# A change to a kernel

A Trainium2 kernel in raw Bass. Each change is traced through the code before it is run; then its result is given, and at the end why.

## The inputs

From the reference program:

~~~python
kernel_name = 'mk_adaln_ffn_d2_seqx_r8_3f1e5d'
~~~

The reference program's inputs, by name, type and shape:

~~~text
x: float32 [64, 32, 512]
itok_B_78_3631: int32 [64]
itok_B_2_6: int32 [64]
L0_cond_log_dt: float32 [32]
L0_cond_C: float32 [32, 64, 2]
L0_cond_log_A_real: float32 [32, 64]
L0_cond_A_imag: float32 [32, 64]
L0_cond_D: float32 [32]
L0_ffn_w1: float32 [1792, 512]
L0_ffn_w1_scale: float32 [14, 4]
L0_ffn_w3: float32 [1792, 512]
L0_ffn_w3_scale: float32 [14, 4]
L0_ffn_w2: float32 [512, 1792]
L0_ffn_w2_scale: float32 [4, 14]
L1_cond_W_gate: float32 [1376, 512]
L1_cond_W_up: float32 [1376, 512]
L1_cond_W_down: float32 [512, 1376]
L1_cond_A_gate: float32 [1, 16, 16, 512]
L1_cond_B_gate: float32 [1, 16, 1376, 16]
L1_cond_A_up: float32 [1, 16, 16, 512]
L1_cond_B_up: float32 [1, 16, 1376, 16]
L1_cond_A_down: float32 [1, 16, 16, 1376]
L1_cond_B_down: float32 [1, 16, 512, 16]
L1_ffn_W: float32 [512, 512]
L1_ffn_b: float32 [512]
~~~

## The kernel

This version passes the check below. Parts that the changes do not touch are left out, as marked.

~~~python
from contextlib import ExitStack
import numpy as np
import concourse.bass as bass
from concourse import mybir
F32 = mybir.dt.float32
F32R = mybir.dt.float32r
BF16 = mybir.dt.bfloat16
I32 = mybir.dt.int32
ALU = mybir.AluOpType
ACT = mybir.ActivationFunctionType
AX = mybir.AxisListType
P = 128
BATCH, HEADS, L = 64, 32, 512
TOK = BATCH * HEADS
KB = L // P
NT = 4
TT = TOK // NT
HPT = HEADS // NT
# ... lines 19 to 24 left out
GB = P // RANK
NG = BATCH // GB
NSUB = TOK // P
GT = GB * HEADS
NSTATE = 64
NA, NB = 16, 32
KROW = L + P
# ... lines 32 to 44 left out
def build(nc, x_t, par, d_row, length, idx, w0, sc0, w1, tab_a, tab_l, tab_bd, wq, bias, rowbase, out):
    with ExitStack() as top:
        scope = [top]
        def sb(name, shape, dt=F32):
            return scope[0].enter_context(nc.sbuf_tensor(name, shape, dt))
        def sem(name):
            return top.enter_context(nc.semaphore(name))
        krev = [nc.dram_tensor(n, (HEADS, KROW), F32, kind="Internal").ap() for n in ("krev_hi", "krev_lo")]
        kept = [nc.dram_tensor(n, (2, P, 2, TT), F32, kind="Internal").ap() for n in ("kept_hi", "kept_lo")]
        ps_g = top.enter_context(nc.psum_tensor("ps_g", [P, 4, 512], F32))
        ps_d = top.enter_context(nc.psum_tensor("ps_d", [P, 4, 512], F32))
        ps_gu = [ps_g[:, i] for i in range(3)]
        ps_t = ps_g[:, 3]
        halves = (ps_g, ps_d)
        G_BANK, U_BANK = (0, 2), (1, 0)
        with ExitStack() as low_ranks:
            scope[0] = low_ranks
            t_hi = sb("t_hi", [P, 2, TOK], F32R)
            t_lo = sb("t_lo", [P, 2, TOK], F32R)
        scope[0] = top
        with ExitStack() as quantised_values:
            scope[0] = quantised_values
            token_b = sb("token_b", [P, KB, 2 * TOK], BF16)
        scope[0] = top
        acc = sb("acc", [P, KB, TOK])
        a_hi = sb("a_hi", [P, KB, TOK], F32R)
# ... lines 71 to 81 stand in the diff
            e3 = sb("e3", [P, 3, HEADS])
            sm = [sb(f"sm{i}", [P, HEADS]) for i in range(8)]
            nri = sb("nri", [P, 2, HEADS])
            wri = sb("wri", [P, 2, HEADS])
            prod = sb("prod", [P, 2, 2, HEADS])
            pin = sb("pin", [P, 9, HEADS])
# ... lines 88 to 106 stand in the diff
        rows = sb("rows", [P, NG], I32)
        rows_h = sb("rows_h", [P, NG], I32)
        ident_b = sb("ident_b", [P, P], BF16)
        ident_r = sb("ident_r", [P, P], F32R)
        ones = sb("ones", [P, P])
        wsum = sb("wsum", [P, 1])
        wm = sb("wm", [P, 1])
        w_inv = sb("w_inv", [P, 1])
        epsb = sb("epsb", [P, 1])
        w_root = sb("w_root", [P, 1])
        scale0 = sb("scale0", [P, NF0, 12])
        chain = [0]
        pool_chain = [0]
        s_chain = sem("s_chain")
        def by_head(t):
            return t[:].rearrange("p k (h b) -> p k h b", b=BATCH)
        def past(eng, s, n):
            if not (isinstance(n, int) and n == 0):
                eng.wait_ge(s, n)
        def mm3(pe, out_ap, st_hi, st_lo, mv_hi, mv_lo, start, stop, skip=False):
            pe.matmul(out_ap, st_hi, mv_hi, start=start, stop=False, skip_group_check=skip)
            pe.matmul(out_ap, st_hi, mv_lo, start=False, stop=False, skip_group_check=skip)
# ... lines 129 to 135 left out
        s_grid, s_sin, s_theta, s_trig, s_sf, s_kp, s_kh, s_kl, s_kz = (sem(n) for n in (
            "s_grid", "s_sin", "s_theta", "s_trig", "s_sf", "s_kp", "s_kh", "s_kl", "s_kz"))
# ... lines 138 to 141 left out
        s_conv, s_cmul, s_yhi, s_ylo = sem("s_conv"), sem("s_cmul"), sem("s_yhi"), sem("s_ylo")
        s_g, s_u, s_silu, s_mul, s_hh, s_hl, s_d = ([sem(f"{n}{f}") for f in range(2)] for n in (
            "s_g", "s_u", "s_silu", "s_mul", "s_hh", "s_hl", "s_d"))
        z_one, z_five, z_six, z_seed, z_m5, z_add = (sem(n) for n in ("z_one", "z_five", "z_six", "z_seed", "z_m5", "z_add"))
        z_tf, z_th, z_tl, z_kept, z_back = sem("z_tf"), sem("z_th"), sem("z_tl"), sem("z_kept"), sem("z_back")
        z_s = [sem(f"z_s{w}") for w in range(2)]
        s_ev, s_evk, s_x1h, s_x1l = sem("s_ev"), sem("s_evk"), sem("s_x1h"), sem("s_x1l")
        s_wall, s_wsum, e_zx = sem("s_wall"), sem("s_wsum"), sem("e_zx")
        c_a, c_tr, c_ah, c_al, c_tp, c_tm, c_th, c_tl = ([sem(f"{n}{i}") for i in range(2)] for n in (
            "c_a", "c_tr", "c_ah", "c_al", "c_tp", "c_tm", "c_th", "c_tl"))
        r_l, r_lt, r_turn = sem("r_l"), sem("r_lt"), sem("r_turn")
        r_lh = [sem(f"r_lh{i}") for i in range(2)]
        r_bh, r_bl, r_bl0, r_adh, r_adl = sem("r_bh"), sem("r_bl"), sem("r_bl0"), sem("r_adh"), sem("r_adl")
        r_tdm, r_tdh, r_tdl = sem("r_tdm"), sem("r_tdh"), sem("r_tdl")
        r_bd, r_bdh, r_bdl, q_bd = sem("r_bd"), sem("r_bdh"), sem("r_bdl"), sem("q_bd")
        q_td, q_tev = sem("q_td"), sem("q_tev")
        e_b, e_cc, e_qm, e_wp, e_wm, e_wq, e_ss, e_am, e_rt, e_cl, e_qb, e_tp, e_qt = (sem(n) for n in (
            "e_b", "e_cc", "e_qm", "e_wp", "e_wm", "e_wq", "e_ss", "e_am", "e_rt", "e_cl", "e_qb", "e_tp", "e_qt"))
        e_w = [sem(f"e_w{i}") for i in range(2)]
        e_zf, e_xs, e_xt, e_y, e_yb, e_gb, e_op, e_od, e_out = (sem(n) for n in (
            "e_zf", "e_xs", "e_xt", "e_y", "e_yb", "e_gb", "e_op", "e_od", "e_out"))
        ss, am, ra, cc, dq = (sb(n, [P, NSUB]) for n in ("ss", "am", "ra", "cc", "dq"))
        with ExitStack() as layer0:
            scope[0] = layer0
            cmask = sb("cmask", [P, KB, BATCH])
            toep_hi = sb("toep_hi", [P, HPT, L], F32R)
            toep_lo = sb("toep_lo", [P, HPT, L], F32R)
            with ExitStack() as lengths:
                scope[0] = lengths
                len_i = sb("len_i", [P, BATCH], I32)
# ... lines 172 to 178 stand in the diff
            k_f = sb("k_f", [NA, HPT, NB])
            drow = sb("drow", [1, HEADS])
            ixr = sb("ixr", [P, NG], I32)
            rowb = sb("rowb", [P, NG], I32)
# ... lines 183 to 193 stand in the diff
                trig = sb("trig", [P, 2, HPT, 64])
                mag = sb("mag", [P, 2, HPT, NA + NB])
                S = sb("S", [P, 2, HPT, NA])
# ... lines 197 to 214 stand in the diff
        pk = ps_d[0:NA, :, 0:HPT * NB].rearrange("a t (h b) -> a t h b", b=NB)
        a_hi4, a_lo4, acc4 = by_head(a_hi), by_head(a_lo), by_head(acc)
        x1b4 = x1b[:].rearrange("p k (b h) -> p k h b", h=HEADS)
# ... lines 218 to 244 stand in the diff
        zf = acc[:, :, TT:2 * TT]
        td_hi, td_lo = t_lo[:, 0, 0:TT], t_lo[:, 1, 0:TT]
        bd_raw, bd_lo = raw[:, 1, 0:2], raw_r[:, 1, 0:2]
        bd_hi = t_hi[:, :, 0:TT]
        bias_sb = raw[:, 1, 2]
        w_q = raw[:, 0, 0:2].rearrange("p a n -> p (a n)").bitcast(BF16).rearrange("p (k n) -> p k n", n=L)
        w_blk = [raw[:, i, 2] for i in range(2)]
        def q_t(t):
            return token_b[:, 2 * (t % 2):2 * (t % 2) + 2, 2 * TT * (2 + t // 2):2 * TT * (3 + t // 2)]
        def y_bank(s):
            return ps_gu[0] if s >= 4 and s % 2 else ps_gu[2]
        def y_row(s):
            return td[:, Y_SLOT[s] * TT:(Y_SLOT[s] + 1) * TT]
        def q_bank(t, j):
            if t >= 2:
                return (ps_gu[1], ps_t[:])[j].bitcast(BF16)
            return (ps_gu[2], ps_gu[1])[j].bitcast(BF16)
        def tiles(f, m):
            return m if f else m - NT
        def half_rows(t):
            return lr_raw[:, :, t % 2 * 3 * P:t % 2 * 3 * P + 3 * P]
        def v_sub(t, i):
            return v_f[:, i] if t >= 2 else zf[:, i]
        o_rows = out.rearrange("b h n -> (b h) n")
        def x_tile(a, t):
            return a[:, :, t * TT:(t + 1) * TT]
        def x_group(a, g):
            return a[:, :, g * GT:(g + 1) * GT]
# ... lines 273 to 280 left out
        def b_rows(f):
            return lr_raw[:, :, f * 2 * P:(f + 1) * 2 * P]
# ... lines 283 to 287 left out
        def tile_half(a, half, t):
            return a[:, 2 * half:2 * half + 2, t * TT:(t + 1) * TT]
        def w_quarter(f, w, half):
            return raw[:, f, w, half * 2 * P:(half + 1) * 2 * P]
        with nc.Block() as block:
            @block.sync
            def _(sp):
# ... lines 295 to 299 left out
                sp.dma_start(len_i[:], bass.AP(tensor=length.tensor, offset=0, ap=[[0, P], [1, BATCH]])).then_inc(s_len, 16)
                sp.dma_start(scale0[:].rearrange("p f c -> p (f c)"),
                             bass.AP(tensor=sc0.tensor, offset=0, ap=[[0, P], [1, NF0 * 12]])).then_inc(s_sc0, 16)
                for f in range(2):
                    sp.dma_start(raw[:, f].rearrange("p a n -> p (a n)"), w0[f]).then_inc(s_raw0[f], 16)
                sp.wait_ge(s_grid, 1)
                for i in range(2):
                    sp.dma_start(krev[i][:, L:KROW], zero[:]).then_inc(s_kz, 16)
                def kernel_rows(t):
                    hs = slice(t * HPT, (t + 1) * HPT)
                    for s_half, half, dst in ((s_kh, k_hi, krev[0]), (s_kl, k_lo, krev[1])):
                        sp.wait_ge(s_half, t)
                        sp.dma_start(dst[hs, 0:L].rearrange("h (a b) -> a h b", b=NB), half[:, t % 2].bitcast(F32)).then_inc(s_kw[t], 16)
                def first_toeplitz():
                    sp.wait_ge(s_kf, 1)
                    sp.dma_start(krev[0][0:HPT, 0:L].rearrange("h (a b) -> a h b", b=NB), k_f[:]).then_inc(s_kw[0], 16)
                    sp.wait_ge(s_kw[0], 16)
                    sp.wait_ge(s_kz, 32)
                    for q in range(4):
                        sp.dma_start(toep_lo[:, 2 * q:2 * q + 2].bitcast(F32),
                                     bass.AP(tensor=krev[0].tensor, offset=2 * q * KROW,
                                             ap=[[1, P], [KROW, 2], [1, L]])).then_inc(s_T[q], 16)
                def toeplitz(t):
                    sp.wait_ge(s_kw[t], 32)
                    for q in range(4):
                        sp.wait_ge(s_conv, 4 * (t - 1) + q + 1)
                        for i, dst in enumerate((toep_hi, toep_lo)):
                            sp.dma_start(dst[:, 2 * q:2 * q + 2].bitcast(F32),
                                         bass.AP(tensor=krev[i].tensor, offset=(t * HPT + 2 * q) * KROW,
                                                 ap=[[1, P], [KROW, 2], [1, L]])).then_inc(s_T[q], 16)
                first_toeplitz()
                sp.dma_start(x_tile(acc, 1), x_tile(x_t, 1)).then_inc(s_x[1], 16)
                kernel_rows(1)
                toeplitz(1)
                for t in range(2, NT):
                    sp.dma_start(x_tile(acc, t), x_tile(x_t, t)).then_inc(s_x[t], 16)
                def weights(c):
                    for f in range(2):
                        sp.wait_ge(s_wlg[f], c)
                        sp.wait_ge(s_wld[f], c)
                    for f in range(2):
                        sp.dma_start(raw[:, f].rearrange("p a n -> p (a n)"),
                                     w0[bass.ds(c * 2 + f, 1)].rearrange("a p n -> p (a n)")).then_inc(s_raw0[f], 16)
                weights(1)
                sp.dma_start(rowb[:], rowbase).then_inc(s_rb, 16)
                with nc.allow_non_contiguous_dma(reason="512 small integers"):
                    for b in range(GB):
                        sp.dma_start(ixr[b * RANK:(b + 1) * RANK, :],
                                     bass.AP(tensor=idx.tensor, offset=b, ap=[[0, RANK], [GB, NG]])).then_inc(s_ix, 16)
# ... lines 349 to 358 stand in the diff
                with sp.Fori(2, NC0) as c:
                    weights(c)
                sp.wait_ge(z_kept, 64)
                for p in range(2):
                    sp.wait_ge(s_u[1], NT * (NC0 - 2) + 2 * p + 2)
                    for a, src in ((a_hi, kept[0]), (a_lo, kept[1])):
                        sp.dma_start(tile_half(a, 0, 2 * p + 1).bitcast(F32), src[p]).then_inc(z_back, 16)
                for f in range(2):
                    sp.wait_ge(s_wlg[f], NC0)
                    sp.wait_ge(s_wld[f], NC0)
                    sp.dma_start(raw[:, f].rearrange("p a n -> p (a n)"), w1[2 - f]).then_inc(s_raw0[f], 16)
                sp.wait_ge(s_wlg[1], NC0 + 1)
                sp.wait_ge(s_wld[1], NC0 + 1)
                sp.dma_start(raw[:, 1].rearrange("p a n -> p (a n)"), w1[3]).then_inc(s_raw0[1], 16)
                with sp.Fori(NC0 + 1, CL) as c:
                    for f in range(2):
                        sp.wait_ge(s_wlg[f], c + f)
                        sp.wait_ge(s_wld[f], c + f)
                        sp.dma_start(raw[:, f].rearrange("p a n -> p (a n)"),
                                     w1[bass.ds(c * 2 + (2 + f - 2 * NC0), 1)].rearrange("a p n -> p (a n)")).then_inc(s_raw0[f], 16)
                for f in range(2):
# ... lines 380 to 386 left out
                sp.dma_start(bias_sb, bass.AP(tensor=bias.tensor, offset=0, ap=[[0, P], [1, L]])).then_inc(e_b, 16)
# ... lines 388 to 392 left out
            def _(pool):
                pool.iota(lgrid[:, 0:2 * NA], [[0, 2], [-NB, NA]], base=NB * (NA - 1), channel_multiplier=0,
                          allow_small_or_imprecise_dtypes=True)
                pool.iota(lgrid[:, 2 * NA:64], [[-1, NB]], base=NB - 1, channel_multiplier=0,
# ... lines 397 to 401 left out
                pool.memset(dm[:], 0.0)
# ... lines 403 to 405 left out
                pool.memset(shift[:, 0:NA], 0.25)
                pool.memset(shift[0:64, 2 * NA:64], 0.25).then_inc(s_plink, 1)
                pool_chain[0] += 1
                pool.iota(pos[:], [[P, KB], [0, BATCH]], base=P - 1, channel_multiplier=-1,
# ... lines 410 to 418 left out
                def magnitudes(t):
                    hs = slice(t * HPT, (t + 1) * HPT)
                    mg = mag[:, t % 2]
                    if t >= 2:
                        pool.wait_ge(s_sf, 3 * (t - 1))
                    pool.memset(mg[:, :, NA - 1:NA], 1.0)
                    link(pool.memset(mg[:, :, NA + NB - 1:NA + NB], 1.0))
                    for e, first, doublings in ((NA + NB, 0, 5), (NA, 5, 4)):
# ... lines 427 to 462 left out
                for g in range(NG):
                    if g >= 2:
                        pool.wait_ge(c_tr[g % 2], g // 2)
                    gather(pool, ar_raw[:, g % 2], tab_a, rows0[:, g:g + 1]).then_inc(c_a[g % 2], 16)
                def step(t):
                    for g in range(2):
                        gather(pool, lr_raw[:, g], tab_l, rows[:, 2 * t + g:2 * t + g + 1]).then_inc(r_l, 16)
# ... lines 470 to 472 left out
                for i in range(2):
                    pool.wait_ge(c_tr[i], NG // 2)
# ... lines 475 to 523 left out
            def _(pe):
                def state_sums(t):
                    pe.wait_ge(s_sf, 3 * (t + 1))
                    pe.matmul(pk[:, t], onehot[:], dm[:, t % 2], start=True, stop=True)
                    for h in range(HPT):
                        last = pe.matmul(pk[:, t, h, :], S[:, t % 2, h, :], Fm[:, t % 2, h, :], start=False, stop=True,
                                         skip_group_check=True)
                    last.then_inc(s_kp, 1)
                def busy_array():
                    pe.wait_ge(s_xh, 1)
                    pe.wait_ge(s_kw[0], 16)
                    for k in range(BUSY):
                        pe.matmul(ps_gu[0], a_hi[:, k % KB, 0:P], a_hi[:, k % KB, 0:TT], start=True, stop=True)
                def conv(t):
                    pe.wait_ge(s_xl, t + 1)
                    for q in range(4):
# ... lines 540 to 553 left out
                        for i in range(2):
                            hh = 2 * q + i
                            for d in range(KB):
                                lags = slice(L - P * (d + 1), L - P * d)
                                h = t * HPT + hh
# ... lines 559 to 562 left out
                def chunk(c, first, last_chunk):
                    for t in range(NT):
                        m = c * NT + t
                        if first:
                            pe.wait_ge(s_ylo, 4 * (t + 1))
# ... lines 568 to 571 left out
                        for f in range(2):
# ... lines 573 to 576 left out
                            for k in range(KB):
                                mv = (a_hi[:, k, t * TT:(t + 1) * TT], a_lo[:, k, t * TT:(t + 1) * TT])
                                last = mm3(pe, ps_gu[G_BANK[f]], gu_hi[:, f, 0, k], gu_lo[:, f, 0, k], *mv,
# ... lines 580 to 585 left out
                            for k in range(KB):
                                mv = (a_hi[:, k, t * TT:(t + 1) * TT], a_lo[:, k, t * TT:(t + 1) * TT])
                                last = mm3(pe, ps_gu[U_BANK[f]], gu_hi[:, f, 1, k], gu_lo[:, f, 1, k], *mv,
# ... lines 589 to 594 left out
                        for f in range(2):
# ... lines 596 to 602 left out
                            for k in range(KB):
                                last = mm3(pe, ps_d[:, k], dn_hi[:, f, k * P:(k + 1) * P], dn_lo[:, f, k * P:(k + 1) * P],
                                           h_hi[:, f], h_lo[:, f], start=(f == 0), stop=(f == 1), skip=True)
                            last.then_inc(s_d[f], 1)
                def seven_products(w, p, c, banks):
                    ta, tb = 2 * p, 2 * p + 1
                    hi, lo = w7[w]
                    sent = (s_g, s_u)[w]
                    n = c * 8 + (4 * p + 2 * w - 16)
                    def product(bank, i, mv_hi, mv_lo, start):
                        for k in range(2):
                            at = slice(k * P, (k + 1) * P)
                            last = mm3(pe, bank, hi[:, i, at], lo[:, i, at], mv_hi[:, k], mv_lo[:, k],
# ... lines 616 to 628 left out
                def down_block(bank, f, start):
                    for k in range(KB):
                        last = mm3(pe, bank[:, k], dn_hi[:, f, k * P:(k + 1) * P], dn_lo[:, f, k * P:(k + 1) * P],
                                   h_hi[:, f], h_lo[:, f], start=start, stop=not start, skip=True)
# ... lines 633 to 660 left out
                def first_group(u):
# ... lines 662 to 667 left out
                    for j in range(2 * KB):
                        last = pe.transpose(first_bank[u][j // KB][:, (j % KB) * P:(j % KB + 1) * P],
                                            ar_raw[:, u, j * P:(j + 1) * P], ident_f[:])
# ... lines 671 to 680 left out
                def transposes(u, n):
                    pe.wait_ge(c_a[u], n * 16 + 16)
                    past(pe, c_al[u], n)
                    for j in range(2 * KB):
                        last = pe.transpose(a_bank[u][:, j * P:(j + 1) * P], ar_raw[:, u, j * P:(j + 1) * P], ident_f[:])
                    last.then_inc(c_tr[u], 1)
                def pair(i, last_pair):
                    for u in range(2):
# ... lines 689 to 695 left out
                        at = bass.ds(i * (2 * GT) + u * GT, GT)
# ... lines 697 to 702 left out
                        last.then_inc(c_tp[u], 1)
                pair(0, False)
                with pe.Fori(1, NG // 2 - 1) as i:
                    pair(i, False)
                pair(NG // 2 - 1, True)
                def gate_up(bank, w, f, slot, t, b_ready):
                    at = slice(t * TT, (t + 1) * TT)
                    for k in range(KB):
                        mm3(pe, bank, gu_hi[:, f, w, k], gu_lo[:, f, w, k], a_hi[:, k, at], a_lo[:, k, at],
                            start=(k == 0), stop=(k == KB - 1))
                    pe.wait_ge(r_bl, b_ready)
                    for g in range(2):
                        at = slice((2 * t + g) * GT, (2 * t + g + 1) * GT)
                        wn = slice(w * P, (w + 1) * P)
                        last = mm3(pe, bank[:, g * GT:(g + 1) * GT], b_hi[:, slot, g, wn], b_lo[:, slot, g, wn],
                                   t_hi[:, w, at], t_lo[:, w, at], start=False, stop=True, skip=True)
                    return last
                def transposes(bank, nf, r):
                    pe.wait_ge(r_l, r * 32 + (32 - 32 * NT))
                    for f in range(nf):
                        for g in range(2):
                            last = pe.transpose(bank[:, (2 * f + g) * P:(2 * f + g + 1) * P],
                                                lr_raw[:, g, (4 + f) * P:(5 + f) * P], ident_f[:])
                    last.then_inc(r_lt, 1)
                def down_part(f, c, t, m, first):
# ... lines 728 to 730 left out
                    for s in range(4):
# ... lines 732 to 736 left out
                        last = mm3(pe, ps_d[:, s], h_hi[:, f, sl], h_lo[:, f, sl], dn_hi[:, f], dn_lo[:, f],
                                   start=first, stop=(f == 1), skip=True)
                    return last
                def lora_hidden(blocks, m):
                    for f, slot in blocks:
                        pe.wait_ge(s_hl[f], tiles(f, m) + 1)
                        for g in range(2):
                            sl = slice(g * P, (g + 1) * P)
                            last = mm3(pe, ps_t[:, g * GT:(g + 1) * GT], ad_hi[:, slot, sl], ad_lo[:, slot, sl],
                                       h_hi[:, f, g * GT:(g + 1) * GT], h_lo[:, f, g * GT:(g + 1) * GT],
# ... lines 747 to 767 left out
                for u in range(2):
                    pe.wait_ge(c_tm[u], NG // 2)
# ... lines 770 to 828 left out
                def product(s):
# ... lines 830 to 837 left out
                    for k in range(KB):
                        at = (s % 2) * L + k * P
# ... lines 840 to 914 left out
            def _(act):
# ... lines 916 to 918 left out
                def sines(t):
                    act.wait_ge(s_theta, t + 1)
                    if t >= 2:
                        act.wait_ge(s_sf, 3 * (t - 1))
# ... lines 923 to 926 left out
                def kernel_high(t):
                    act.wait_ge(s_kp, t + 1)
                    if t == 3:
                        act.wait_ge(s_kw[1], 32)
                    act.activation(k_hi[:, t % 2], pk[:, t], ACT.Copy).then_inc(s_kh, 1)
                def conv_high(t, pairs=(0, 1, 2, 3)):
                    for q in pairs:
                        h0 = t * HPT + 2 * q
                        act.wait_ge(s_cmul, 4 * t + q + 1)
                        act.activation(a_hi4[:, :, h0:h0 + 2].rearrange("p k h b -> p h k b"),
                                       ytmp[:, q % 2].rearrange("p h (k b) -> p h k b", k=KB), ACT.Copy).then_inc(s_yhi, 1)
                sines(0)
                x_high(0)
                act.wait_ge(s_kp, 1)
                act.activation(k_f[:], pk[:, 0], ACT.Copy).then_inc(s_kf, 1)
                sines(1)
                for f in range(2):
                    act.wait_ge(s_wsc[f], 1)
                    act.activation(gu_hi[:, f].rearrange("p a k n -> p (a k n)"),
                                   raw[:, f, 0:2].rearrange("p a n -> p (a n)"), ACT.Copy).then_inc(s_whg[f], 1)
# ... lines 947 to 950 left out
                    act.activation(dn_hi[:, f], raw[:, f, 2], ACT.Copy).then_inc(s_whd[f], 1)
# ... lines 952 to 960 left out
                def sums_high(w, c):
                    hi, lo = w7[w]
                    for f in range(2):
                        act.wait_ge(s_wsc[f], c + 2)
                    act.activation(hi[:, A11:A12 + 1].rearrange("p i n -> p (i n)"), raw[:, 0, w], ACT.Copy)
                    act.activation(hi[:, A22], w_quarter(1, w, 1), ACT.Copy)
                    act.wait_ge(z_s[w], c * 4)
                    act.activation(hi[:, W1:W4 + 1], w7_f[w][1][:, W1:W4 + 1], ACT.Copy).then_inc(s_whg[w], 1)
# ... lines 969 to 975 left out
                def seven_chunk(c, direct_next):
                    for p in range(2):
# ... lines 978 to 997 left out
                        keep_fifth(1, p, c, other, h_f[:, 3])
                        seeds(1, p, c, other, 1)
                        for i in range(4):
# ... lines 1001 to 1003 left out
                            act.activation(h_hi[:, f], s_four[:, i], ACT.Copy).then_inc(s_hh[f], 1)
                            if p and direct_next and i in (1, 3):
                                act.wait_ge(s_wsc[f_of[i]], c + 2)
                                act.wait_ge(s_u[1], m + 2)
                                act.activation(gu_hi[:, f_of[i]].rearrange("p a k n -> p (a k n)"),
                                               raw[:, f_of[i], 0:2].rearrange("p a n -> p (a n)"),
# ... lines 1010 to 1013 left out
                    for f in range(2):
                        act.wait_ge(s_d[f], c * NT + NT)
                        act.activation(dn_hi[:, f], raw[:, f, 2], ACT.Copy).then_inc(s_whd[f], 1)
                f_of = {1: 0, 3: 1}
                def chunk(c, first, last_chunk, second=False):
                    for t in range(NT):
                        m = c * NT + t
                        for f in range(2):
# ... lines 1022 to 1028 left out
                            act.activation(h_hi[:, f], s_act[:, f], ACT.Copy).then_inc(s_hh[f], 1)
# ... lines 1030 to 1032 left out
                            elif t == NT - 1:
# ... lines 1034 to 1038 left out
                                act.activation(gu_hi[:, f].rearrange("p a k n -> p (a k n)"),
                                               raw[:, f, 0:2].rearrange("p a n -> p (a n)"), ACT.Copy).then_inc(s_whg[f], 1)
# ... lines 1041 to 1069 left out
                        if t == NT - 1:
                            for f in range(2):
                                act.wait_ge(s_d[f], m + 1)
                                act.activation(dn_hi[:, f], raw[:, f, 2], ACT.Copy).then_inc(s_whd[f], 1)
# ... lines 1074 to 1085 left out
                def split(u, n):
                    act.wait_ge(c_tr[u], n + 1)
                    past(act, c_tp[u], n)
                    act.activation(ar_hi[:, u].rearrange("p k n -> p (k n)"), a_bank[u], ACT.Copy).then_inc(c_ah[u], 1)
                def pair(i, last_pair):
                    for u in range(2):
# ... lines 1092 to 1095 left out
                        act.activation(t_hi[:, :, bass.ds(i * (2 * GT) + u * GT, GT)],
                                       tm[:, u].rearrange("p (a n) -> p a n", a=2), ACT.Copy).then_inc(c_th[u], 1)
                        if not last_pair:
                            at = bass.ds(i * (2 * GT) + (2 + u) * GT, GT)
                            act.activation(a_hi[:, :, at], x1b[:, :, at], ACT.Copy).then_inc(s_x1h, 1)
                pair(0, False)
                with act.Fori(1, NG // 2 - 1) as i:
                    pair(i, False)
                pair(NG // 2 - 1, True)
                def gate(f, m):
                    act.wait_ge(s_g[f], tiles(f, m) + 1)
                    act.wait_ge(s_hl[f], tiles(f, m))
                    act.activation(s_act[:, f], ps_gu[G_BANK[f]], ACT.Silu).then_inc(s_silu[f], 1)
                def hidden_high(f, m, r):
                    act.wait_ge(s_mul[f], tiles(f, m) + 1)
                    act.wait_ge(s_d[1], m)
                    act.wait_ge(q_td, r + 1)
                    act.activation(h_hi[:, f], s_act[:, f], ACT.Copy).then_inc(s_hh[f], 1)
                def down_rows(nf, r):
                    act.wait_ge(r_lt, r + 1)
                    act.wait_ge(q_td, r + 1)
                    act.activation(ad_hi[:, 0:nf].rearrange("p f n -> p (f n)"), ps_t[:, 0:2 * P * nf],
                                   ACT.Copy).then_inc(r_adh, 1)
                def b_split(nf, r):
                    act.wait_ge(r_l, r * 32 + (32 - 32 * NT))
                    for f in range(nf):
                        act.activation(b_hi[:, f], b_rows(f), ACT.Copy).then_inc(r_bh, 1)
                def next_gate_up(f, c):
                    act.wait_ge(s_raw0[f], c * 16 + (16 + 16 * f))
                    act.activation(gu_hi[:, f].rearrange("p a k n -> p (a k n)"), lanes(raw[:, f]),
# ... lines 1126 to 1137 stand in the diff
                    m = M1 + t
                    hidden_high(1, m, t)
                    act.wait_ge(r_lt, t + 1)
                    act.wait_ge(q_td, t + 1)
                    act.activation(ad_hi[:, t % 2], ps_t[:, 0:2 * P], ACT.Copy).then_inc(r_adh, 1)
                    act.wait_ge(s_u[1], m + 1)
                    if t + 2 < NT:
                        half_b_split(t + 2)
                    if t + 1 < NT:
                        gate(1, m + 1)
                    else:
                        next_gate_up(1, NC0)
                        b_split(2, NT)
                        act.wait_ge(s_d[1], m + 1)
                        act.activation(dn_hi[:, 1], raw[:, 1, 2], ACT.Copy).then_inc(s_whd[1], 1)
                with act.Fori(NC0 + 1, CL) as c:
                    for t in range(NT):
                        m = c * NT + t
                        r = c * NT + (t - M1)
                        last_tile = t == NT - 1
                        for f in range(2):
# ... lines 1159 to 1167 left out
                        if last_tile:
                            act.wait_ge(s_d[1], m + 1)
                            for f in range(2):
                                act.activation(dn_hi[:, f], raw[:, f, 2], ACT.Copy).then_inc(s_whd[f], 1)
# ... lines 1172 to 1177 left out
                def td_high(t):
# ... lines 1179 to 1182 left out
                    act.activation(td_hi, td[:, t * TT:(t + 1) * TT], ACT.Copy).then_inc(r_tdh, 1)
                def squares(t):
                    act.wait_ge(e_zf, t + 1)
                    for i in range(4):
# ... lines 1187 to 1189 left out
                        act.activation(junk[:, s % 2], zf[:, i], ACT.Square, accum_out=ss[:, s:s + 1]).then_inc(e_ss, 1)
                def roots(t):
                    act.wait_ge(e_ss, 4 * t + 4)
                    act.activation(ra[:, 4 * t:4 * t + 4], ss[:, 4 * t:4 * t + 4], ACT.Sqrt, scale=1.0 / L,
# ... lines 1194 to 1250 left out
            def _(dve):
# ... lines 1252 to 1278 left out
                ar, ai, ut, _, den, d2, em, t0 = (t[:] for t in sm)
# ... lines 1280 to 1286 left out
                def angles(t):
                    hs = slice(t * HPT, (t + 1) * HPT)
# ... lines 1289 to 1291 left out
                    if t >= 2:
                        dve.wait_ge(s_sf, 3 * (t - 1))
                    tt(theta[:], bc(r0[:, hs], 2, 64), bc(lgrid[:], 1, HPT), ALU.mult)
                    tt(theta[:], theta[:], bc(shift[:], 1, HPT), ALU.add)
# ... lines 1296 to 1321 left out
                lo, up_ = slice(0, 64), slice(64, P)
                tt(c1[lo], prod[lo, 0, 0], prod[lo, 1, 1], ALU.add)
                tt(c1[up_], prod[up_, 0, 1], prod[up_, 1, 0], ALU.subtract)
                tt(c2[lo], prod[lo, 0, 1], prod[lo, 1, 0], ALU.subtract)
                stt(c2[up_], prod[up_, 0, 0], -1.0, prod[up_, 1, 1], ALU.mult, ALU.subtract)
                def state_tables(t):
                    hs = slice(t * HPT, (t + 1) * HPT)
                    tg, mg, st, fm = trig[:, t % 2], mag[:, t % 2], S[:, t % 2], Fm[:, t % 2]
                    dve.wait_ge(s_trig, t + 1)
                    if t >= 2:
                        dve.wait_ge(s_kp, t - 1)
                    tt(st, bc(c1[:, hs], 2, NA), tg[:, :, 0:NA], ALU.mult)
                    tt(S2[:], bc(c2[:, hs], 2, NA), tg[:, :, NA:2 * NA], ALU.mult)
                    tt(st, st, S2[:], ALU.add)
                    dve.wait_ge(s_mag, t + 1)
                    dve.tensor_tensor(st, st, mg[:, :, 0:NA], ALU.mult).then_inc(s_sf, 1)
                    dve.tensor_copy(dm[:, t % 2, :, NB - 1], drow[:, hs]).then_inc(s_sf, 1)
                    dve.tensor_tensor(fm, tg[:, :, 2 * NA:64], mg[:, :, NA:NA + NB], ALU.mult).then_inc(s_sf, 1)
                def kernel_low(t):
# ... lines 1341 to 1343 left out
                    dve.tensor_tensor(k_lo[:, t % 2], pk[:, t], k_hi[:, t % 2].bitcast(F32), ALU.subtract).then_inc(s_kl, 1)
# ... lines 1345 to 1349 left out
                link(dve.memset(onehot[:, NA - 1:NA], 1.0))
                def first_scale(f):
                    dve.wait_ge(s_raw0[f], 16)
                    w = raw[:, f].rearrange("p a (k n) -> p (a k) n", n=P)
# ... lines 1354 to 1359 left out
                def first_gate_up_low(f):
                    dve.wait_ge(s_whg[f], 1)
                    dve.tensor_tensor(gu_lo[:, f].rearrange("p a k n -> p (a k n)"), raw[:, f, 0:2].rearrange("p a n -> p (a n)"),
                                      gu_hi[:, f].rearrange("p a k n -> p (a k n)").bitcast(F32),
                                      ALU.subtract).then_inc(s_wlg[f], 1)
                def first_down_low(f):
                    dve.wait_ge(s_whd[f], 1)
                    dve.tensor_tensor(dn_lo[:, f], raw[:, f, 2], dn_hi[:, f].bitcast(F32), ALU.subtract).then_inc(s_wld[f], 1)
                def low_half(t, q):
                    j = 4 * t + q
                    h0 = t * HPT + 2 * q
                    dve.wait_ge(s_yhi, j + 1)
                    hv = a_hi4[:, :, h0:h0 + 2].rearrange("p k h b -> p h k b").bitcast(F32)
                    dve.tensor_tensor(a_lo4[:, :, h0:h0 + 2].rearrange("p k h b -> p h k b"),
                                      ytmp[:, q % 2].rearrange("p h (k b) -> p h k b", k=KB), hv, ALU.subtract).then_inc(s_ylo, 1)
                def mask(t, q):
                    j = 4 * t + q
                    dve.wait_ge(s_conv, j + 1)
                    if j >= 2:
                        dve.wait_ge(s_yhi, j - 1)
                        dve.wait_ge(s_ylo, j - 1)
                    dve.tensor_tensor(ytmp[:, q % 2], conv_bank[q % 2].rearrange("p (i n) -> p i n", i=2),
# ... lines 1382 to 1428 left out
                def weight_sums(w, c):
                    lo = w7_f[w][1]
                    for f in range(2):
                        dve.wait_ge(s_wsc[f], c + 2)
                    s1, s2, s3, s4 = (lo[:, i] for i in (W1, W2, W3, W4))
# ... lines 1434 to 1439 left out
                def sums_low(w, c):
                    hi, lo = w7[w]
                    dve.wait_ge(s_whg[w], c + 2)
                    dve.tensor_tensor(lo[:, A11:A12 + 1].rearrange("p i n -> p (i n)"), raw[:, 0, w],
                                      hi[:, A11:A12 + 1].rearrange("p i n -> p (i n)").bitcast(F32), ALU.subtract)
                    dve.tensor_tensor(lo[:, A22], w_quarter(1, w, 1), hi[:, A22].bitcast(F32), ALU.subtract)
                    dve.tensor_tensor(lo[:, W1:W4 + 1], w7_f[w][1][:, W1:W4 + 1], hi[:, W1:W4 + 1].bitcast(F32),
                                      ALU.subtract).then_inc(s_wlg[w], 1)
                def weight_scales(c):
                    for f in range(2):
                        dve.wait_ge(s_raw0[f], c * 16 + 32)
                        w = raw[:, f].rearrange("p a (k n) -> p (a k) n", n=P)
# ... lines 1452 to 1456 left out
                def four_low(i, f, m):
                    dve.wait_ge(s_hh[f], m + 1 + i // 2)
                    dve.wait_ge(s_d[f], m + i // 2)
                    dve.tensor_tensor(h_lo[:, f], s_four[:, i], h_hi[:, f].bitcast(F32), ALU.subtract).then_inc(s_hl[f], 1)
                def direct_gate_up_low(f, c):
                    dve.wait_ge(s_whg[f], c + 2)
                    dve.tensor_tensor(gu_lo[:, f].rearrange("p a k n -> p (a k n)"),
                                      raw[:, f, 0:2].rearrange("p a n -> p (a n)"),
                                      gu_hi[:, f].rearrange("p a k n -> p (a k n)").bitcast(F32),
# ... lines 1466 to 1468 left out
                def seven_chunk(c, direct_next):
                    for p in range(2):
# ... lines 1471 to 1481 left out
                        elif not direct_next:
                            dve.wait_ge(s_g[1], m + 2)
                            weight_sums(0, c)
                            sums_low(0, c)
                        b2, b3, b5 = other[:, 1], other[:, 2], other[:, 3]
                        spare = h_f[:, 3]
# ... lines 1488 to 1505 left out
                        if p and not direct_next:
                            weight_sums(1, c)
# ... lines 1508 to 1517 left out
                    for f in range(2):
                        dve.wait_ge(s_whd[f], c + 2)
                        dve.tensor_tensor(dn_lo[:, f], raw[:, f, 2], dn_hi[:, f].bitcast(F32),
                                          ALU.subtract).then_inc(s_wld[f], 1)
                def chunk(c, first, last_chunk, second=False):
                    for t in range(NT):
                        m = c * NT + t
                        for f in range(2):
# ... lines 1526 to 1531 left out
                            dve.tensor_tensor(h_lo[:, f], s_act[:, f], h_hi[:, f].bitcast(F32), ALU.subtract).then_inc(s_hl[f], 1)
                            if second:
# ... lines 1534 to 1540 left out
                                if t == NT - 1:
                                    weight_sums(f, c)
# ... lines 1543 to 1549 left out
                            elif t == NT - 1:
                                dve.wait_ge(s_whg[f], c + 2)
                                dve.tensor_tensor(gu_lo[:, f].rearrange("p a k n -> p (a k n)"),
                                                  raw[:, f, 0:2].rearrange("p a n -> p (a n)"),
                                                  gu_hi[:, f].rearrange("p a k n -> p (a k n)").bitcast(F32),
# ... lines 1555 to 1559 left out
                        if t == 1 and not last_chunk:
                            for f in range(2):
                                dve.wait_ge(s_raw0[f], c * 16 + 32)
                                w = raw[:, f].rearrange("p a (k n) -> p (a k) n", n=P)
# ... lines 1564 to 1574 left out
                        ps_heads = ps_d[:].rearrange("p k (h b) -> p k h b", b=BATCH)
                        hs = slice(t * HPT, (t + 1) * HPT)
                        if last_chunk and t == NT - 1:
                            for b, n in ((0, GB), (GB, GB), (2 * GB, BATCH - 2 * GB)):
# ... lines 1579 to 1588 left out
                        if t == NT - 1:
                            for f in range(2):
                                dve.wait_ge(s_whd[f], c + 2)
                                dve.tensor_tensor(dn_lo[:, f], raw[:, f, 2], dn_hi[:, f].bitcast(F32),
# ... lines 1593 to 1605 left out
                link(dve.tensor_copy(len_f[:], len_i[:]))
                dve.wait_ge(s_grid, 3)
                link(dve.tensor_tensor(cmask[:], pos[:], bc(len_f[:], 1, KB), ALU.is_lt))
# ... lines 1609 to 1638 left out
                dve.tensor_reduce(wsum[:], w_all[:], AX.X, ALU.add, apply_absolute_value=True).then_inc(s_wsum, 1)
# ... lines 1640 to 1648 left out
                def pair(i, last_pair):
                    for u in range(2):
# ... lines 1651 to 1653 left out
                        dve.wait_ge(c_tp[u], i + 1)
                        past(dve, c_tl[u], i)
                        dve.tensor_tensor(tm[:, u].rearrange("p (a n) -> p a n", a=2), t_bank[u],
                                          bc(lmask[:], 1, 2), ALU.mult).then_inc(c_tm[u], 1)
                        dve.wait_ge(c_th[u], i + 1)
                        at = bass.ds(i * (2 * GT) + u * GT, GT)
                        dve.tensor_tensor(t_lo[:, :, at], tm[:, u].rearrange("p (a n) -> p a n", a=2),
                                          t_hi[:, :, at].bitcast(F32), ALU.subtract).then_inc(c_tl[u], 1)
                        if not last_pair:
                            ahead = bass.ds(i * (2 * GT) + (2 + u) * GT, GT)
# ... lines 1664 to 1667 left out
                with dve.Fori(1, NG // 2 - 1) as i:
                    pair(i, False)
                pair(NG // 2 - 1, True)
# ... lines 1671 to 1678 left out
                def hidden_low(f, m):
                    dve.wait_ge(s_hh[f], tiles(f, m) + 1)
                    dve.tensor_tensor(h_lo[:, f], s_act[:, f], h_hi[:, f].bitcast(F32), ALU.subtract).then_inc(s_hl[f], 1)
# ... lines 1682 to 1685 left out
                def td_add(t, r):
                    dve.wait_ge(q_td, r + 2)
                    ts = td[:, t * TT:(t + 1) * TT]
                    dve.tensor_tensor(ts, ts, ps_t[:], ALU.add).then_inc(q_tev, 1)
                def b_split(nf, before):
                    for f in range(nf):
                        dve.wait_ge(r_bh, before + f + 1)
                        ins = dve.tensor_tensor(b_lo[:, f], b_rows(f), b_hi[:, f].bitcast(F32), ALU.subtract)
                        ins.then_inc(r_bl if f == nf - 1 else r_bl0, 1)
                def next_gate_up(f, c):
                    dve.wait_ge(s_whg[f], c + (1 + f))
                    dve.tensor_tensor(gu_lo[:, f].rearrange("p a k n -> p (a k n)"), lanes(raw[:, f]),
                                      gu_hi[:, f].rearrange("p a k n -> p (a k n)").bitcast(F32),
                                      ALU.subtract).then_inc(s_wlg[f], 1)
                def next_down(f, c):
                    dve.wait_ge(s_whd[f], c + (1 + f))
                    dve.tensor_tensor(dn_lo[:, f], raw[:, f, 2], dn_hi[:, f].bitcast(F32),
                                      ALU.subtract).then_inc(s_wld[f], 1)
                def half_b_split(t):
                    dve.wait_ge(r_bh, t + 1)
                    dve.tensor_tensor(b_lo[:, t % 2], half_rows(t)[:, :, 0:2 * P], b_hi[:, t % 2].bitcast(F32),
# ... lines 1707 to 1709 left out
                for t in range(NT):
# ... lines 1711 to 1724 left out
                    dve.tensor_copy(td[:, t * TT:(t + 1) * TT], ps_t[:]).then_inc(q_tev, 1)
# ... lines 1726 to 1783 left out
                def quantise(t, i):
# ... lines 1785 to 1787 left out
                    at = slice((i % 2) * L, (i % 2 + 1) * L)
# ... lines 1789 to 1804 left out
                def td_masked(t):
                    td_add(t, RL + t)
                    dve.wait_ge(q_tev, RL + t + 2)
                    ts = td[:, t * TT:(t + 1) * TT]
                    dve.tensor_tensor(ts.rearrange("p (g n) -> p g n", g=2), ts.rearrange("p (g n) -> p g n", g=2),
                                      bc(lmask[:], 1, 2), ALU.mult).then_inc(r_tdm, 1)
                def td_low(t):
                    dve.wait_ge(r_tdh, t + 1)
                    dve.tensor_tensor(td_lo, td[:, t * TT:(t + 1) * TT], td_hi.bitcast(F32), ALU.subtract).then_inc(r_tdl, 1)
                dve.wait_ge(e_wp, 1)
                link(dve.tensor_scalar(wm[:], ps_gu[2][:, 0:1], 1.0 / (L * L), EPS, ALU.mult, ALU.max))
# ... lines 1816 to 1895 left out
def kernel(**inputs):
# ... lines 1897 to 1912 left out
    def slots(gate, up, down, rows_reversed):
        return np.stack([by_block(gate, rows_reversed), by_block(up, rows_reversed),
                         down.reshape(L, -1, P).transpose(1, 2, 0)], axis=2).reshape(-1, P, 3 * L)
    half_first = [2 * NC1 - 1] + list(range(2 * NC1 - 1))
    lay = {
# ... lines 1918 to 1928 left out
        "tab_a": np.stack([a["L1_cond_A_gate"][0], a["L1_cond_A_up"][0]], axis=2).reshape(EXP * RANK, 2 * L),
# ... lines 1930 to 1934 left out
        "tab_bd": a["L1_cond_B_down"][0].transpose(0, 2, 1).reshape(EXP * RANK, L),
        "wq": a["L1_ffn_W"].T.reshape(KB, P, L).transpose(1, 0, 2),
        "bias": a["L1_ffn_b"][None, :],
        "rowbase": np.repeat((np.arange(P)[:, None] % RANK).astype(np.int32), NG, axis=1),
# ... lines 1939 to 1947 left out
    args.append(nc.dram_tensor("out_0", (BATCH, HEADS, L), F32, kind="ExternalOutput").ap())
# ... lines 1949 to 1951 left out
~~~

## The check

Each version is built for the chip and then run in the instruction-level simulator with its race detector on. The run must end, and the outputs must be finite and agree with the reference within bounds. A version can fail by a data race, a semaphore race, a deadlock, NaN or inf, wrong values, a read of memory that it has not written, or a refusal by the build. The simulator fills memory that was never written with NaN and refuses most reads of bytes that still belong to an earlier tile.

## Change 1, to the kernel above

~~~diff
--- before.py
+++ after.py
@@ -71,11 +71,6 @@
         a_lo = sb("a_lo", [P, KB, TOK], F32R)
         dn_hi = sb("dn_hi", [P, 2, L], F32R)
         dn_lo = sb("dn_lo", [P, 2, L], F32R)
-        with ExitStack() as same_place:
-            scope[0] = same_place
-            raw_r = sb("raw_r", [P, 2, 3, L], F32R)
-            scope[0] = top
-        raw = sb("raw", [P, 2, 3, L])
         with ExitStack() as state_space:
             scope[0] = state_space
             par_sb = sb("par_sb", [P, 4, HEADS])
@@ -88,19 +83,52 @@
             tmp = [sb(f"tmp{i}", [P, 9 * HEADS]) for i in range(4)]
             kint = sb("kint", [P, 9 * HEADS], I32)
             trig_small = (sb("sin1", [P, HEADS])[:], sb("sin2", [P, HEADS])[:])
+            ytmp = sb("ytmp", [P, 2, 2, KB * BATCH])
+            dm = sb("dm", [1, 2, HPT, NB])
+            k_hi = sb("k_hi", [NA, 2, HPT, NB], F32R)
+            k_lo = sb("k_lo", [NA, 2, HPT, NB], F32R)
         scope[0] = top
+        with ExitStack() as hidden_unrounded:
+            scope[0] = hidden_unrounded
+            h_f = sb("h_f", [P, 4, TT])
+            scope[0] = top
+        h_hi = sb("h_hi", [P, 2, TT], F32R)
+        h_lo = sb("h_lo", [P, 2, TT], F32R)
+        with ExitStack() as all_weights:
+            scope[0] = all_weights
+            w_all = sb("w_all", [P, KB * L])
+        with ExitStack() as weights_unrounded:
+            scope[0] = weights_unrounded
+            w7_f = [[sb(f"w7_{w}_{n}_f", [P, 7, 2 * P]) for n in ("hi", "lo")] for w in range(2)]
+        with ExitStack() as weight_sums:
+            scope[0] = weight_sums
+            w7 = [[sb(f"w7_{w}_{n}", [P, 7, 2 * P], F32R) for n in ("hi", "lo")] for w in range(2)]
+        with ExitStack() as projections:
+            scope[0] = projections
+            ar_raw = sb("ar_raw", [P, 2, 2 * L])
+            tm = sb("tm", [P, 2, 2 * GT])
+        scope[0] = top
+        lr_raw = sb("lr_raw", [P, 2, 6 * P])
+        junk = sb("junk", [P, 2, L], BF16)
+        b_hi = sb("b_hi", [P, 2, 2, 2 * P], F32R)
+        gu_lo = sb("gu_lo", [P, 2, 2, KB, P], F32R)
+        with ExitStack() as same_place:
+            scope[0] = same_place
+            v_f = sb("v_f", [P, 4, L])
+            scope[0] = top
+        gu_hi = sb("gu_hi", [P, 2, 2, KB, P], F32R)
+        with ExitStack() as same_place:
+            scope[0] = same_place
+            raw_r = sb("raw_r", [P, 2, 3, L], F32R)
+            scope[0] = top
+        raw = sb("raw", [P, 2, 3, L])
         with ExitStack() as four_outputs:
             scope[0] = four_outputs
             s_four = sb("s_four", [P, 4, TT])
         scope[0] = top
         s_act = sb("s_act", [P, 2, TT])
         qb = sb("qb", [P, 2, 2 * L], BF16)
-        with ExitStack() as hidden_unrounded:
-            scope[0] = hidden_unrounded
-            h_f = sb("h_f", [P, 4, TT])
-            scope[0] = top
-        h_hi = sb("h_hi", [P, 2, TT], F32R)
-        h_lo = sb("h_lo", [P, 2, TT], F32R)
+        scope[0] = top
         lmask = sb("lmask", [P, GT])
         ident_f = sb("ident_f", [P, P])
         rows0 = sb("rows0", [P, NG], I32)
@@ -172,7 +200,6 @@
                 len_f = sb("len_f", [P, BATCH])
                 pos = sb("pos", [P, KB, BATCH])
             scope[0] = layer0
-            ytmp = sb("ytmp", [P, 2, 2, KB * BATCH])
             coef = [sb(f"coef{i}", [P, HEADS]) for i in range(2)]
             turns = sb("turns", [P, HEADS])
             pw = sb("pw", [P, 9, HEADS])
@@ -183,11 +210,8 @@
             pow2 = sb("pow2", [P, 9])
             lgrid = sb("lgrid", [P, 64])
             shift = sb("shift", [P, 64])
-            dm = sb("dm", [1, 2, HPT, NB])
             onehot = sb("onehot", [1, NA])
             zero = sb("zero", [HEADS, P])
-            k_hi = sb("k_hi", [NA, 2, HPT, NB], F32R)
-            k_lo = sb("k_lo", [NA, 2, HPT, NB], F32R)
             with ExitStack() as tables:
                 scope[0] = tables
                 theta = sb("theta", [P, HPT, 64])
@@ -197,18 +221,14 @@
                 S2 = sb("S2", [P, HPT, NA])
                 Fm = sb("Fm", [P, 2, HPT, NB])
             scope[0] = layer0
-            w_pad = sb("w_pad", [P, 304])
-            w_all = sb("w_all", [P, KB * L])
         scope[0] = top
         with ExitStack() as sums_unrounded:
             scope[0] = sums_unrounded
             x_sum_hi_f, x_sum_lo_f = ([sb(f"x_sum{i}_{n}_f", [P, 2, 2, TT]) for i in (2, 3, 4)] for n in ("hi", "lo"))
-            w7_f = [[sb(f"w7_{w}_{n}_f", [P, 7, 2 * P]) for n in ("hi", "lo")] for w in range(2)]
         scope[0] = top
         with ExitStack() as sums_of_blocks:
             scope[0] = sums_of_blocks
             x_sum_hi, x_sum_lo = ([sb(f"x_sum{i}_{n}", [P, 2, 2, TT], F32R) for i in (2, 3, 4)] for n in ("hi", "lo"))
-            w7 = [[sb(f"w7_{w}_{n}", [P, 7, 2 * P], F32R) for n in ("hi", "lo")] for w in range(2)]
         scope[0] = top
         x1b = sb("x1b", [P, KB, TOK])
         z = x1b[:].rearrange("p k t -> p (k t)").rearrange("p (s n) -> p s n", n=L)
@@ -218,27 +238,16 @@
         conv_bank = (ps_t[:], ps_gu[2])
         with ExitStack() as projections:
             scope[0] = projections
-            ar_raw = sb("ar_raw", [P, 2, 2 * L])
             ar_hi = sb("ar_hi", [P, 2, 2 * KB, P], F32R)
             ar_lo = sb("ar_lo", [P, 2, 2 * KB, P], F32R)
-            tm = sb("tm", [P, 2, 2 * GT])
         t_bank = [b.rearrange("p (a n) -> p a n", a=2) for b in (ps_t[:], ps_gu[2])]
         a_bank = [ps_d[:, 2 * u:2 * u + 2].rearrange("p c n -> p (c n)") for u in range(2)]
         first_bank = [(ps_t[:], ps_gu[2]), (ps_gu[1], ps_gu[0])]
         scope[0] = top
-        lr_raw = sb("lr_raw", [P, 2, 6 * P])
-        junk = sb("junk", [P, 2, L], BF16)
-        b_hi = sb("b_hi", [P, 2, 2, 2 * P], F32R)
+        b_lo = sb("b_lo", [P, 2, 2, 2 * P], F32R)
         ad_hi = sb("ad_hi", [P, 2, 2 * P], F32R)
         ad_lo = sb("ad_lo", [P, 2, 2 * P], F32R)
-        b_lo = sb("b_lo", [P, 2, 2, 2 * P], F32R)
         td = sb("td", [P, TOK])
-        gu_lo = sb("gu_lo", [P, 2, 2, KB, P], F32R)
-        with ExitStack() as same_place:
-            scope[0] = same_place
-            v_f = sb("v_f", [P, 4, L])
-            scope[0] = top
-        gu_hi = sb("gu_hi", [P, 2, 2, KB, P], F32R)
         CL = NC0 + NC1 - 1
         M1, ML = NC0 * NT, CL * NT
         RL = ML - M1
@@ -349,10 +358,8 @@
                 for t in range(2, NT):
                     kernel_rows(t)
                     toeplitz(t)
-                sp.wait_ge(s_sf, 3 * NT)
-                sp.wait_ge(s_kp, NT)
+                sp.wait_ge(s_ylo, 4 * NT)
                 sp.dma_start(w_all[:], wq.rearrange("p k n -> p (k n)")).then_inc(s_wall, 16)
-                sp.wait_ge(s_ylo, 4 * NT)
                 for p in range(2):
                     for a, dst in ((a_hi, kept[0]), (a_lo, kept[1])):
                         sp.dma_start(dst[p], tile_half(a, 0, 2 * p + 1).bitcast(F32)).then_inc(z_kept, 16)
@@ -1126,12 +1133,12 @@
                                    ACT.Copy).then_inc(s_whg[f], 1)
                 act.wait_ge(s_id, 2)
                 act.activation(ident_r[:], ident_f[:], ACT.Copy).then_inc(s_id, 1)
-                act.wait_ge(c_tp[0], NG // 2)
+                act.wait_ge(c_tl[0], NG // 2)
                 def half_b_split(t):
                     act.wait_ge(r_lh[t % 2], t // 2 * 32 + 32)
                     act.activation(b_hi[:, t % 2], half_rows(t)[:, :, 0:2 * P], ACT.Copy).then_inc(r_bh, 1)
                 half_b_split(0)
-                act.wait_ge(c_tp[1], NG // 2)
+                act.wait_ge(c_tl[1], NG // 2)
                 half_b_split(1)
                 gate(1, M1)
                 for t in range(NT):
~~~

### Trace

1. Diff, in order.
- `raw`/`raw_r` move from after `dn_lo` to after `gu_hi`.
- `state_space` moves to directly after `dn_lo` and gains `ytmp`, `dm`, `k_hi`, `k_lo`.
- `h_f`/`h_hi`/`h_lo` move up. After them come `w_all`, `w7_f`, `w7` and `ar_raw`+`tm`, all over one base. Then `lr_raw`, `junk`, `b_hi`, `gu_lo`, `v_f`/`gu_hi`, `raw` are placed.
- In `layer0`, `ytmp`, `dm`, `k_hi`, `k_lo`, `w_pad`, `w_all` disappear.
- `w7_f`/`w7` leave the x_sum scopes; `ar_raw`, `tm`, `lr_raw`, `junk`, `b_hi`, `gu_lo`, `gu_hi` leave the late part; `b_lo` is reordered.
- SP: the `w_all` load drops its `s_sf` and `s_kp` waits and now follows `s_ylo >= 4*NT`.
- ACT: the waits before the first two `half_b_split` calls go from `c_tp` to `c_tl`.

2. Sizes. TOK=2048, TT=512, HPT=8. GB = P // RANK = 8, so GT=256 and NG=8. A scope that exits gives its bytes to the next allocation. A check on this reading: the old `layer0` sums to cmask 1024, toep 32768, ytmp 4096, coef 256, turns 128, pw 1152, k_f 1024, drow 128, ixr 32, rowb 32, pow2 64 (padded), lgrid and shift 512, dm 2048, onehot 64, zero 512, k 4096 = 47936. With `w_pad` 1216 it reaches 49152, exactly the end of the six 8192-byte x_sums, so `w_all` began where `w7` began. The stack reading holds.

3. New central region, offsets from the end of `dn_lo`. `state_space`: small tensors 10112, ytmp to 14208, dm to 16256, k_hi to 18304, k_lo to 20352. `h_*` 0-8192; `w_all` 8192-16384; `w7` 8192-36864; `ar_raw` to 16384, `tm` to 20480; `lr_raw` to 14336, `junk` to 16384, `b_hi` to 20480; `gu_lo` to 28672; `gu_hi` to 36864; `raw` to 49152; `s_four` to 57344. Does the early `gu_hi`/`gu_lo` write hit live state tensors? They start at 20480, past 20352. It does not.

4. `w7` against `gu_lo`: formerly `gu_lo` sat 12288 above `w7` (61440-49152); now 20480-8192 = 12288. The relation is unchanged, and so is `w_all` over `w7`'s first 8192 bytes.

5. Can the `w_all` load land on a live `ytmp`, `dm` or k tensor? It waits `s_ylo >= 16`. Each `low_half` reads `ytmp` after `dve.wait_ge(s_yhi, j + 1)`, so both readers are done at 16. `dm` is read before `s_kp`, and the k rows are stored before `sp.wait_ge(s_kw[t], 32)` in `toeplitz(3)`. That closes the dropped waits for these bytes. The tables no longer share bytes with `w_all`.

6. ACT hunk: `b_hi` at 16384-20480 is now exactly `tm`. `tm[:, u]` is last read by DVE in the subtraction with `.then_inc(c_tl[u], 1)`. `half_b_split(0)` writes b_hi[:,0], 16384-18432, the bytes of tm[:,0], after `c_tl[0] >= 4`. `half_b_split(1)` waits on `c_tl[1]`. Both are covered. `lr_raw` now lies on `ar_raw`; the Pool waits `c_tr[i] >= NG // 2` before step gathers, although the gather lines following are left out.

7. `layer0` without `ytmp`. The inner scope `lengths` allocates `len_i` [P,64] I32 (256), `len_f` (256) and `pos` (1024), then closes. What follows it reuses its bytes. From 33792: `len_i` 33792-34048, `len_f` -34304, `pos` -35328. Before the change that space was the first 1536 bytes of the 4096-byte `ytmp`, first written by `mask`, which itself reads the finished `cmask`.

8. After the change the next tensors are `coef` (two of 128): 33792-34048, all of `len_i`; `turns` 34048-34176 and `pw` 34176-35328, all of `len_f` and `pos`. The two totals are both 1536 bytes. Are their lifetimes disjoint?

9. `len_i` is filled by `sp.dma_start(len_i[:], ...).then_inc(s_len, 16)` near the start. It is read by `link(dve.tensor_copy(len_f[:], len_i[:]))`, late in the DVE stream. `pos` is filled by `pool.iota(pos[:], ...)`, and DVE waits `dve.wait_ge(s_grid, 3)` just before `cmask`.

10. When is `coef` written? The name binding of `c1`, `c2` is left out, but `c1[lo]` and `c2[up_]` have the [P, HEADS] shape, must live through all four `state_tables`, and `sm` is bound to other names in the printed unpacking. `coef` is the only printed pair that fits. The `tt(c1[lo], ...)` lines stand inline, before `def state_tables`, hence earlier in DVE's order than the `len_f` copy.

11. Consequence: `c1`/`c2` overwrite `len_i` before it is read, if the load has landed. The load may equally land afterwards and destroy `c1`/`c2`. The printed grid wait stands behind these writes, and the wait on `s_len`, whose line is left out, belongs at the copy. If it stands there, the SP load and the DVE writes touch the same 256 bytes with nothing between them.

12. The second pair: Pool's `pos` iota writes 34304-35328, inside `pw` (34176-35328), the powers for the magnitudes. The printed DVE wait for that iota is the one before `cmask`, after the tables' preparation. The writer of `pw` is left out. Likewise `len_f` falls on `turns` and the first element row of `pw`, which `angles` and `magnitudes` would use if called for later tiles afterwards.

13. Could the order be fortunate, every length operation completing first? No: `cmask` is formed after the inline coefficient code. Even a perfectly ordered schedule with the load first would leave floating-point bits of `c1` where the copy reads the lengths, a read that the simulator refuses.

14. Weighing: the central region and moved waits close. The collision of `len_i`/`len_f`/`pos` with `coef`/`turns`/`pw` does not. With the detector on, the unordered DMA write against the DVE write of `coef` (and the iota against `pw`) is expected to be met before any comparison of values. A refused read of bytes that now belong to another tensor comes second, if a hidden wait happens to order the pair. The forecast is a data race.

Verdict before the run: it fails with a data race (chance of passing: 4 in 100).

### Result

The version failed with a data race.

~~~text
RaceCondition: Single-core race (core 0)
WRITE(pw) without proper synchronization with prior op WRITE(pos) which is Pool instruction #23, but this WRITE is only synchronized with Pool instructions through #22.
Prior Instruction I-282 :  PL Iota out=[dt.float32@pos_set:[[256, 128], [1, 256]]] pattern=[[128, 4], [0, 64]] base=127 channel_multiplier=-1  update:S[s_grid]++1
Current Instruction I-5526 : DVE TensorScalarPtr wait:S[s_chain]>=35 out=[dt.float32@pw_set:[[288, 128], [1, 288]]] in=[dt.float32@tmp3_set:[[288, 128], [1, 288]], 1, dt.float32@kint_set:[[288, 128], [1, 288]]] op0=AluOpType.add reverse0=False op1=AluOpType.mult reverse1=False apply_transpose=False is_tensor_scalar_addr=False is_scalar_tensor_tensor=True is_tensor_tensor_scan=False negate_second_output=False  update:S[s_chain]++1
  Fi
~~~

## Trying a fix

Step 12 found it: Pool #23, the `pos` iota, against the DVE write of `pw` (I-5526), synchronised only through #22; the message is cut after that. Since `len_i` and `len_f` collide too, a repair must give all three bytes unused until `cmask` exists; those of `qb` add no space.

~~~diff
--- before.py
+++ after.py
@@ -128,4 +128,10 @@
         scope[0] = top
         s_act = sb("s_act", [P, 2, TT])
+        with ExitStack() as lengths:
+            scope[0] = lengths
+            len_i = sb("len_i", [P, BATCH], I32)
+            len_f = sb("len_f", [P, BATCH])
+            pos = sb("pos", [P, KB, BATCH])
+            scope[0] = top
         qb = sb("qb", [P, 2, 2 * L], BF16)
         scope[0] = top
@@ -195,10 +201,4 @@
             toep_hi = sb("toep_hi", [P, HPT, L], F32R)
             toep_lo = sb("toep_lo", [P, HPT, L], F32R)
-            with ExitStack() as lengths:
-                scope[0] = lengths
-                len_i = sb("len_i", [P, BATCH], I32)
-                len_f = sb("len_f", [P, BATCH])
-                pos = sb("pos", [P, KB, BATCH])
-            scope[0] = layer0
             coef = [sb(f"coef{i}", [P, HEADS]) for i in range(2)]
             turns = sb("turns", [P, HEADS])
~~~

The 1536 bytes of the three tensors fit in the 4096 of `qb`, so no total grows and `coef`, `turns` and `pw` share nothing with them. `s_four` also covers these bytes, but it belongs to `seven_chunk`, after the masks that read `cmask`. The remaining risks are a left-out early use of `qb` or `s_four`, and a second overlap in the moved region that the first message hid. A pass is more likely than not. Chance of passing: 80 in 100.

The patched version passed the check.

The run confirms that the three tensors no longer collide with `coef`, `turns` and `pw`, and that no second overlap stopped the check; nothing was run on a chip. The patch cures the fault without a new wait and keeps the moved region. It gives up the reuse of the `lengths` bytes inside `layer0`. That `s_four` is first used after the masks was a guess, since the calls of `seven_chunk` and `mask` are left out. The same holds for `qb`, none of whose uses is printed.

## Why change 1 failed

The rule that decides the case comes from the code and the message: names that share bytes need every earlier access ordered before the reuse, across engines as well. Before the change, `ytmp` took these bytes in `layer0`. Its printed writer on DVE is `mask`, whose calls are left out; they presumably come after `dve.wait_ge(s_grid, 3)` and the forming of `cmask`.

A chip would likely be harmed too (not run). The engines run independently and synchronise only through semaphores. A late iota damages `pw`. An early one loses `pos`, since a DVE already past the `s_grid` wait would have been synchronised with the iota; the `pw` write therefore precedes the `cmask` read.

The trace in hindsight. The forecast was right. Steps 7, 8 and 12 decided it: the byte ranges recount correctly, and step 12 names the reported pair.

Step 10 is false in "`coef` is the only printed pair that fits": `trig_small` is also a printed pair of `[P, HEADS]` tensors, `sin1` and `sin2`. The binding of `c1` and `c2` is left out, so steps 11 and 13 rest on a guess, as does the `s_len` wait. Step 7's claim that `mask` reads `cmask` rests on a cut line.

The result settles the doubt about `pw`: its unseen writer is not ordered after the iota. The `len_i` load against `coef`, named as a further fault, was not reported; the patched version does not have that overlap.

To carry over. When a tensor is moved out of a stack-like allocation, list which tensors now inherit the bytes of a scope closed just before it, and check each new occupant's first write against all accesses to the old names, including those on other engines.
